# A change to a kernel

A Trainium2 kernel in raw Bass. Each change is traced through the code before it is run; then its result is given, and at the end why.

## The inputs

From the reference program:

~~~python
kernel_name = 'mk_vit_tower_postln_d4_tok_img1024_r4_0de6cd'
~~~

The reference program's inputs, by name, type and shape:

~~~text
x: float32 [32, 3, 96, 96]
L0_tok_W: float32 [256, 768]
L0_tok_b: float32 [256]
L0_tok_cls_token: float32 [1, 1, 256]
L0_tok_pos_embedding: float32 [1, 37, 256]
L0_attn_Wq: float32 [256, 256]
L0_attn_Wk: float32 [256, 256]
L0_attn_Wv: float32 [256, 256]
L0_attn_Wout: float32 [256, 256]
L0_attn_bout: float32 [256]
L0_ffn_Wr: float32 [256, 8]
L0_ffn_Wg: float32 [8, 256, 512]
L0_ffn_Wu: float32 [8, 256, 512]
L0_ffn_Wd: float32 [8, 512, 256]
L1_attn_splat_positions: float32 [64, 256]
L1_attn_splat_log_scales: float32 [64]
L1_attn_splat_amplitudes: float32 [64]
L1_attn_Wv: float32 [256, 256]
L1_attn_Wo: float32 [256, 256]
L1_ffn_w_gate: float32 [16, 256]
L1_ffn_w1_e: float32 [16, 128, 256]
L1_ffn_w3_e: float32 [16, 128, 256]
L1_ffn_w2_e: float32 [16, 256, 128]
L1_ffn_w1_s: float32 [256, 256]
L1_ffn_w3_s: float32 [256, 256]
L1_ffn_w2_s: float32 [256, 256]
L2_attn_Wq: float32 [256, 256]
L2_attn_Wk: float32 [256, 256]
L2_attn_Wv: float32 [256, 256]
L2_attn_Wf1: float32 [256, 32]
L2_attn_Wf2: float32 [32, 512]
L2_attn_Wg1: float32 [256, 32]
L2_attn_Wg2: float32 [32, 256]
L2_attn_Wo: float32 [256, 256]
L2_attn_norm_w: float32 [256]
L2_ffn_w_gate: int32 [768, 256]
L2_ffn_w_up: int32 [768, 256]
L2_ffn_w_down: int32 [256, 768]
L3_attn_Wqkv_w: float32 [768, 256]
L3_attn_Wqkv_b: float32 [768]
L3_attn_conv_w: float32 [256, 256, 3]
L3_attn_conv_b: float32 [256]
L3_attn_out_w: float32 [256, 256]
L3_attn_out_b: float32 [256]
L3_ffn_r1_w: float32 [128, 262]
L3_ffn_r1_b: float32 [128]
L3_ffn_r2_w: float32 [32, 128]
L3_ffn_w_up: float32 [32, 1024, 256]
L3_ffn_w_down: float32 [32, 256, 512]
L3_ffn_a_up: float32 [16, 256, 256]
L3_ffn_a_down: float32 [16, 256, 128]
~~~

## The kernel

This version passes the check below. Parts that the changes do not touch are left out, as marked.

~~~python
from contextlib import ExitStack
import numpy as np
import concourse.bass as bass
from concourse import mybir
F32 = mybir.dt.float32
I32 = mybir.dt.int32
U32 = mybir.dt.uint32
ALU = mybir.AluOpType
ACT = mybir.ActivationFunctionType
AX = mybir.AxisListType.X
P = 128
B = 32
T = 37
SP = 64
D = 256
KD = D // P
NG = 4
GI = B // NG
GN = GI * T
NT = B * T
# ... lines 21 to 31 left out
NJ = sum(b * n for _, b, n, _ in BLOCKS) + T % 2
NR = sum(max(0, min(b, T - c)) for _, b, _, _ in BLOCKS for c in range(b, T, 2 * b)) + T
LN_EPS = 1e-5
CONST = {}
def build_constants():
# ... lines 37 to 54 left out
    both = lambda f: np.stack([valid & f(*x) for x in lefts], 1)
    parts["left"] = both(lambda lv, j, c: (t > j) & (t < c))
    parts["pick_left"] = both(lambda lv, j, c: t == j)
    parts["right"] = np.stack([valid & (t >= c) & (t <= t_) for lv, t_, c in rights], 1)
    parts["pick_right"] = np.stack([valid & (t == t_) for lv, t_, c in rights], 1)
    parts["head_mean"] = (r[:, None] // 32 == r[None, :] // 32) / 32.0
    parts["pair_mask"] = mask
    parts["head_rows"] = r[:, None] // HD == np.arange(8)[None, :]
    parts["pair_rows"] = r[:, None] // SP == np.arange(2 * HD)[None, :] // HD
    parts["not_before"] = -1.0 * (r[:, None] >= r[None, :])
    parts["slot_base"] = np.broadcast_to(SP * np.arange(32), (P, 32))
    parts["tail"] = np.stack([r < B * T % P, -3.0 * (r >= B * T % P)], 1)
    parts["tril4"] = np.broadcast_to((np.arange(4)[None, :] < np.arange(4)[:, None]).reshape(1, 16), (P, 16))
    at = 0
    out = []
    for name, a in parts.items():
        a = np.asarray(a, np.float32)
# ... lines 72 to 74 left out
    return np.ascontiguousarray(np.concatenate(out, 1))
CONSTS = build_constants()
def bcast(ap, at, n):
    dims = list(ap.ap)
    return bass.AP(ap.tensor, ap.offset, dims[:at + 1] + [[0, n]] + dims[at + 1:])
def tower(nc, inp, out, scratch):
    ctx = ExitStack()
    with ctx:
        def sb(name, shape, dt=F32):
            return ctx.enter_context(nc.sbuf_tensor(name, shape, dt))
        def sem(name):
            return ctx.enter_context(nc.semaphore(name))
        hP = sb("hP", [P, KD, B, SP])
        acc = sb("acc", [P, KD, NT])
        xc = sb("xc", [P, KD, NT])
        rs = sb("rs", [P, NT])
        aT = sb("aT", [P, KD, B, CP])
        ring = sb("ring", [P, 2, RING])
        cst = sb("cst", [P, CONSTS.shape[1]])
        wA = sb("wA", [P, WA])
        arena = sb("arena", [P, AR])
        spare = sb("spare", [P, SPARE])
        zcol = sb("zcol", [P, 1])
        epscol = sb("epscol", [P, 1])
        PS = ctx.enter_context(nc.psum_tensor("PS", [P, 8, 512], F32))
# ... lines 100 to 112 left out
        def hpair(k, p):
            return hP[:, k, 2 * p:2 * p + 2, :].rearrange("q a t -> q (a t)")
# ... lines 115 to 120 left out
        pads_zeroed = sem("pads_zeroed")
# ... lines 122 to 141 left out
        def block_before(eng, n):
            eng.wait_ge(h_ready, NG * (n + 1))
        NH = B // 4
        RES_END = {0: NH, 2: NH + NG, 4: NH + 2 * NG, 6: 2 * NH + 2 * NG}
        def ln_pe(layer):
            pe = nc.tensor
            if layer % 2:
                pe.wait_ge(ffn_acc, FFN_END[layer])
            else:
                pe.wait_ge(res_ready, RES_END[layer])
            for g in range(NG):
                for k in range(KD):
                    mm = pe.matmul(PS[:, g, 0:GN], const("mean"), acc[:, k, g * GN:(g + 1) * GN],
                                   start=(k == 0), stop=(k == KD - 1))
                mm.then_inc(mean_ready, 1)
            for g in range(NG):
                pe.wait_ge(sq_ready, NG * layer + g + 1)
                for k in range(KD):
                    mm = pe.matmul(PS[:, NG + g, 0:GN], const("mean"), acc[:, k, g * GN:(g + 1) * GN],
                                   start=(k == 0), stop=(k == KD - 1))
                mm.then_inc(var_ready, 1)
        def ln_dve(layer):
            v = nc.vector
            for g in range(NG):
                n = NG * layer + g + 1
                sl = slice(g * GN, (g + 1) * GN)
                v.wait_ge(mean_ready, n)
                v.tensor_tensor(xc[:, :, sl], acc[:, :, sl], bcast(PS[:, g, 0:GN], 0, KD),
                                ALU.subtract).then_inc(xc_ready, 1)
            for g in range(NG):
                n = NG * layer + g + 1
                sl = slice(g * GN, (g + 1) * GN)
                v.wait_ge(xc_ready, n)
                v.wait_ge(rstd_ready, n)
                for k in range(KD):
                    ins = v.tensor_tensor(hgroup(k, g), compact(xc[:, k, sl]), compact(rs[:, sl]), ALU.mult)
                ins.then_inc(h_ready, 1)
        def ln_act(layer):
            a = nc.scalar
            for g in range(NG):
                n = NG * layer + g + 1
                sl = slice(g * GN, (g + 1) * GN)
                a.wait_ge(xc_ready, n)
                a.activation(acc[:, :, sl], xc[:, :, sl], ACT.Square).then_inc(sq_ready, 1)
            for g in range(NG):
                n = NG * layer + g + 1
                sl = slice(g * GN, (g + 1) * GN)
                a.wait_ge(var_ready, n)
                ins = a.activation(rs[:, sl], PS[:, NG + g, 0:GN], ACT.Ln, bias=epscol[:, 0:1])
            act_then(ins)
            for g in range(NG):
                sl = slice(g * GN, (g + 1) * GN)
                a.activation(rs[:, sl], rs[:, sl], ACT.Exp, scale=-0.5).then_inc(rstd_ready, 1)
        def per(ap, n):
            return bass.AP(ap.tensor, ap.offset, list(ap.ap) + [[0, n]])
        def start_sync():
            nc.sync.dma_start(cst[:, :], inp["consts"]).then_inc(cst_loaded, 16)
        def start_pool():
            pool = nc.gpsimd
            pool.memset(hP[:, :, :, :], 0.0).then_inc(pads_zeroed, 1)
# ... lines 202 to 212 stand in the diff
        tok_side = tw(2 * (T + 2)).rearrange("q (k n) -> q k n", k=2)
        tok_pos = arena[:, 4 * 6 * GT:4 * 6 * GT + 2 * T].rearrange("q (k n) -> q k n", k=2)
        tok_x = arena[:, 0:4 * 6 * GT].rearrange("q (g k n) -> q g k n", g=4, k=6)
        x_loaded = [sem(f"x_loaded{g}") for g in range(NG)]
        tok_ready = sem("tok_ready")
        def tok_sync():
            sp = nc.sync
            sp.dma_start(wA[:, 0:6 * D + 2 * (T + 2)], inp["tok_w"]).then_inc(wA_loaded, 16)
            for g in range(NG):
                sp.dma_start(tok_x[:, g].rearrange("q k n -> q (k n)"), inp["patches"][g]).then_inc(x_loaded[g], 16)
# ... lines 223 to 258 left out
        def project_dve(bias):
            v = nc.vector
            for g in range(NG):
                proj_count["n"] += 1
                v.wait_ge(proj_ready, proj_count["n"])
                for c in range(KD):
                    ins = v.scalar_tensor_tensor(out=compact(acc[:, c, g * GN:(g + 1) * GN]),
# ... lines 266 to 268 left out
        HN = 4 * T
        ma = carve(arena, AR)
        q_s = ma(2 * NT).rearrange("q (c n) -> q c n", c=2)
# ... lines 272 to 311 left out
        CHUNK, CHUNK_BANK, CHUNK_PREV, CHUNK_READ = {}, {}, {}, {}
        for m in range(2):
# ... lines 314 to 323 left out
            for (kind, j), bank in zip(keys, banks):
# ... lines 325 to 327 left out
                CHUNK_BANK[key] = bank
                CHUNK_PREV[key] = last.get(bank)
                last[bank] = key
# ... lines 331 to 334 left out
                else:
                    CHUNK_READ[key] = (heads_read, 1 + sum(s is heads_read for s, _ in CHUNK_READ.values()))
        PROLOGUE_LAST = {4: ("v", 1), 5: ("k", 2), 6: ("q", 2)}
        def await_read(eng, m, kind, j):
            s, n = CHUNK_READ[m, kind, j]
            eng.wait_ge(s, n)
        def await_keys(eng, m, j):
            eng.wait_ge(keys_spread, m * NH + j + 1)
# ... lines 343 to 355 left out
        def attention_pe(m, wq, wk, wv, wo, conv):
# ... lines 357 to 361 left out
            def heads(kind, j, w):
                bank = begin(kind, j)
# ... lines 364 to 368 left out
            def value_rows(j):
                bank = begin("v", j)
# ... lines 371 to 377 left out
            def convolve(j):
                bank = begin("c", j)
# ... lines 380 to 387 left out
            def project(j):
                bank = begin("o", j)
# ... lines 390 to 467 left out
        def attention_act(m, bias):
# ... lines 469 to 472 left out
            def evacuate_turned(n):
# ... lines 474 to 476 left out
                src = PS[:, 4:6, :].rearrange("q b (m i t) -> q (b m) i t", m=4, i=2)
                a.activation(pt_s, src[:, :, :, 0:T], ACT.Copy).then_inc(pt_ready, 1)
            def evacuate_heads(kind, j):
                key = (m, kind, j)
                a.wait_ge(chunk_ready, CHUNK[key] + 1)
                src = PS[:, CHUNK_BANK[key], 0:2 * HN].rearrange("q (c i t) -> q c i t", c=2, i=4)
# ... lines 483 to 489 left out
                if bias is None:
                    a.activation(dst, src, ACT.Identity, bias=zcol[:, 0:1], scale=scale).then_inc(heads_read, 1)
                else:
                    a.activation(dst[:, 0], src[:, 0], ACT.Identity, bias=bias[:, b:b + 1], scale=scale)
                    a.activation(dst[:, 1], src[:, 1], ACT.Identity, bias=bias[:, b + 1:b + 2],
# ... lines 495 to 526 left out
        def attention_dve(m, vbias, obias):
            v = nc.vector
            def shift(n):
                src = PS[:, 2 * (n % 2):2 * (n % 2) + 2, 0:8 * T].rearrange("q b (h j) -> q b h j", h=8)
# ... lines 531 to 535 left out
                if m:
                    dve_then(v.tensor_tensor(dst.rearrange("q (b h) j -> q b h j", b=2), src,
# ... lines 538 to 540 left out
                else:
                    dve_then(v.tensor_reduce(mx.rearrange("q (b h) -> q b h", b=2), src, AX, ALU.max))
                    v.tensor_tensor(dst.rearrange("q (b h) j -> q b h j", b=2), src,
# ... lines 544 to 565 left out
            def residual(j):
                v.wait_ge(chunk_ready, CHUNK[m, "o", j] + 1)
                for c in range(KD):
                    ins = v.scalar_tensor_tensor(out=acc[:, c, j * HN:(j + 1) * HN].rearrange("q (i t) -> q i t", i=4),
# ... lines 570 to 603 left out
        a0_wv = w0(512).rearrange("q (k n) -> q k n", k=2)
        a0_wo = w0(512).rearrange("q (k n) -> q k n", k=2)
        a0_b = w0(2)
        attn0_loaded = sem("attn0_loaded")
        rows_cleared = sem("rows_cleared")
        def block0_loads():
# ... lines 610 to 616 stand in the diff
            block_before(nc.tensor, 0)
            nc.tensor.wait_ge(attn0_loaded, 16)
            attention_pe(0, a0_wq, a0_wk, a0_wv, a0_wo, None)
            ln_pe(0)
        def block0_act():
            block_before(nc.scalar, 0)
            attention_act(0, None)
            ln_act(0)
        def block0_dve():
            block_before(nc.vector, 0)
            nc.vector.wait_ge(attn0_loaded, 16)
            attention_dve(0, None, a0_b)
            ln_dve(0)
# ... lines 630 to 632 left out
        tmp = fa(4 * GN).rearrange("q (s c n) -> q s c n", s=2, c=2)
        cb = fa(2 * NT).rearrange("q (s n) -> q s n", s=2)
        FA = fa.at
        ffn_up = sem("ffn_up")
        ffn_sg = sem("ffn_sg")
        ffn_hid = sem("ffn_hid")
        ffn_down = sem("ffn_down")
        ffn_out = sem("ffn_out")
        ffn_acc = sem("ffn_acc")
        ring_full = [sem(f"ring_full{i}") for i in range(2)]
# ... lines 643 to 648 stand in the diff
            FFN_STEP[n], FFN_OG[n], FFN_RING[n], FFN_CB[n] = count
            count[0] += e * NG * u
            count[1] += e * NG
            count[2] += e // 2 if w else 0
            count[3] += e // 2 if w else 0
            FFN_END[n] = count[1]
# ... lines 655 to 657 left out
        def ffn_loop(eng, n, body):
            body(0, True)
            if FFN[n][0] > 2:
                with eng.Fori(1, FFN[n][0] // 2) as i:
                    body(i, False)
        def ffn_sync(n, wait_combine):
            sp = nc.sync
            E, U, w, r = FFN[n]
# ... lines 666 to 690 stand in the diff
            S = len(order)
            def body(i, first):
                base = FFN_STEP[n] + i * S
                ogs = FFN_OG[n] + i * 2 * NG
                def out_product(x, step, ogs):
                    s, g, u = order[x]
                    pe.wait_ge(ffn_hid, step + 1)
                    if u == 0 and not (isinstance(ogs, int) and ogs + s * NG + g < 2):
                        pe.wait_ge(ffn_out, ogs + s * NG + g - 1)
                    for c in range(KD):
                        at = u * UNIT + 4 * P + c * P
                        mm = pe.matmul(PS[:, 4 + 2 * (g % 2) + c, 0:GN], ring[:, s, at:at + P], hact[:, x % 2, :],
                                       start=(u == 0), stop=(u == U - 1))
                    mm.then_inc(ffn_down, 1)
                for x, (s, g, u) in enumerate(order):
                    step = base + x
                    if g == 0 and u == 0:
                        if weights_ready:
                            weights_ready(pe)
                        else:
                            pe.wait_ge(ring_full[s], 16 * (FFN_RING[n] + i + 1))
                    if not (isinstance(step, int) and step < 2):
                        pe.wait_ge(ffn_hid, step - 1)
                    for b in range(2):
                        for k in range(KD):
                            at = u * UNIT + (2 * b + k) * P
                            mm = pe.matmul(PS[:, 2 * (x % 2) + b, 0:GN], ring[:, s, at:at + P], hgroup(k, g),
                                           start=(k == 0), stop=(k == KD - 1))
                    mm.then_inc(ffn_up, 1)
                    if x:
# ... lines 721 to 726 stand in the diff
            body.last()
        def ffn_act(n):
            a = nc.scalar
            order = ffn_order(n)
            def body(i, first):
                for x in range(len(order)):
                    step = FFN_STEP[n] + i * len(order) + x
                    a.wait_ge(ffn_up, step + 1)
                    if not (isinstance(step, int) and step < 2):
                        a.wait_ge(ffn_hid, step - 1)
                    a.activation(sg[:, x % 2, :], PS[:, 2 * (x % 2), 0:GN], ACT.Silu).then_inc(ffn_sg, 1)
            ffn_loop(a, n, body)
        def ffn_begin_dve():
            v = nc.vector
# ... lines 741 to 747 stand in the diff
            S = len(order)
            v.wait_ge(acc_begun, (n + 1) // 2)
            def body(i, first):
                def hidden(x):
                    step = FFN_STEP[n] + i * S + x
                    v.wait_ge(ffn_sg, step + 1)
                    if not (isinstance(step, int) and step < 2):
                        v.wait_ge(ffn_down, step - 1)
                    v.tensor_tensor(hact[:, x % 2, :], sg[:, x % 2, :], PS[:, 2 * (x % 2) + 1, 0:GN],
                                    ALU.mult).then_inc(ffn_hid, 1)
                def add_output(s, g, i, peeled):
                    og = FFN_OG[n] + i * 2 * NG + s * NG + g
                    sl = slice(g * GN, (g + 1) * GN)
                    v.wait_ge(ffn_down, FFN_STEP[n] + i * S + (s * NG + g + 1) * U)
                    if not (isinstance(og, int) and og < 2):
                        v.wait_ge(ffn_acc, og - 1)
                    src = PS[:, 4 + 2 * (g % 2):6 + 2 * (g % 2), 0:GN]
                    if r is None:
                        if s:
                            v.wait_ge(ffn_acc, og - 3)
                        v.tensor_tensor(tmp[:, g % 2], src, acc[:, :, sl], ALU.add).then_inc(ffn_out, 1)
# ... lines 769 to 790 stand in the diff
            steps["dve"] += 1
# ... lines 792 to 806 stand in the diff
        gate_loaded = sem("gate_loaded")
        gate_ready = sem("gate_ready")
        gate_shifted = sem("gate_shifted")
        gate_exp = sem("gate_exp")
        comb_ready = sem("comb_ready")
        combT_ready = sem("combT_ready")
        combT_copied = sem("combT_copied")
        comb_stored = sem("comb_stored")
        ga = carve(arena, AR)
        ga(FA)
        g_lg, g_gt, g_eq, g_pre, g_sel, g_rst, g_e, g_c = [ga(256) for _ in range(8)]
        g_m8 = ga(128).rearrange("q (a b) -> q a b", b=8)
        g_room, g_sum, g_rec = ga(64), ga(64), ga(64)
# ... lines 820 to 830 stand in the diff
            pe = nc.tensor
            pe.wait_ge(comb_ready, c + 1)
            for p in range(NP):
                mm = pe.transpose(PS[0:E, p // 4, (p % 4) * P:(p % 4 + 1) * P], tile3(g_c, E)[:, p, :], ident)
            mm.then_inc(combT_ready, 1)
        def combine_dve(c, E):
            v = nc.vector
            v.wait_ge(combT_ready, c + 1)
            src = PS[0:E, 0:4, :].rearrange("q b (a t) -> q (b a) t", t=SP)[:, :, 0:T]
            v.tensor_copy(g_T[0:E].rearrange("q (a t) -> q a t", t=T), src).then_inc(combT_copied, 1)
        def combine_sync(c, E):
            nc.sync.wait_ge(combT_copied, c + 1)
            nc.sync.dma_start(scratch[c, 0:E, :], g_T[0:E]).then_inc(comb_stored, 16)
            nc.sync.wait_ge(comb_stored, 16 * (c + 1))
        g0_w = gate_w[:, 0:16].rearrange("q (k e) -> q k e", k=2)
        g1_w = gate_w[:, 16:48].rearrange("q (k e) -> q k e", k=2)
        def block1_sync():
            nc.sync.dma_start(gate_w[:, :], inp["gates"]).then_inc(gate_loaded, 16)
            ffn_sync(1, lambda sp: combine_sync(0, 8))
        def block1_pe():
            block_before(nc.tensor, 1)
            nc.tensor.wait_ge(gate_loaded, 16)
            logits_pe(g0_w, 8)
            combine_pe(0, 8)
            nc.tensor.wait_ge(combT_copied, 1)
            ffn_pe(1)
            ln_pe(1)
        def block1_act():
            a = nc.scalar
            block_before(a, 1)
            a.wait_ge(gate_shifted, 1)
            a.activation(tile3(g_e, 8), tile3(g_e, 8), ACT.Exp).then_inc(gate_exp, 1)
            ffn_act(1)
            ln_act(1)
        def block1_dve():
            v = nc.vector
            block_before(v, 1)
            ffn_begin_dve()
            v.wait_ge(gate_ready, 1)
            lg, gt, eq, pre, sel, rst, e, c = [tile3(x, 8) for x in (g_lg, g_gt, g_eq, g_pre, g_sel, g_rst, g_e, g_c)]
            dve_then(v.tensor_copy(lg, PS[:, 0, 0:128].rearrange("q (a b) -> q a b", b=8)))
            choose_dve(lg, 16, 8, 2, sel, (g_m8, gt, eq, pre, g_room[:, 0:16]), rst)
            v.tensor_tensor(e, lg, per(g_m8[:, :, 0], 8), ALU.subtract).then_inc(gate_shifted, 1)
            v.wait_ge(gate_exp, 1)
            dve_then(v.tensor_tensor(c, e, sel, ALU.mult))
# ... lines 876 to 879 left out
            ffn_dve(1)
            ln_dve(1)
# ... lines 882 to 889 left out
        sp_sq = s2(2 * NT).rearrange("q (k n) -> q k n", k=2)
        sp_raw = s2(NT)
# ... lines 892 to 918 left out
        def block2_pe():
            pe = nc.tensor
            block_before(pe, 2)
# ... lines 922 to 931 left out
            for p in range(NP):
                if p >= 4:
                    pe.wait_ge(sp_v_evac, p - 3)
                for k in range(KD):
                    mm = pe.matmul(PS[:, 4 + p % 4, 0:D], hpair(k, p), sp_wv[:, k, :], start=(k == 0), stop=(k == 1))
# ... lines 937 to 976 left out
        def block2_act():
            a = nc.scalar
            block_before(a, 2)
# ... lines 980 to 985 left out
            for g in range(NG):
                a.wait_ge(sp_d2_ready, g + 1)
                sl = slice(g * GN, (g + 1) * GN)
                a.activation(sp_raw[0:S2, sl], sp_raw[0:S2, sl], ACT.Exp, scale=sp_col[0:S2, 3:4]).then_inc(sp_exp_ready, 1)
# ... lines 990 to 995 left out
        def block2_dve():
            v = nc.vector
            block_before(v, 2)
# ... lines 999 to 1036 left out
                if p >= 2:
                    v.wait_ge(sp_u_ready, p - 1)
                v.tensor_copy(sp_cb[0:S2, p % 2], per(sp_c[0:S2, 2 * p:2 * p + 2], P)).then_inc(sp_c_ready, 1)
                if p >= 2:
                    out_rows_of(p - 2)
            out_rows_of(NP - 2)
# ... lines 1043 to 1076 stand in the diff
            s4 = g_e.rearrange("q (a b) -> q a b", b=4)
            t1, gs = g_gt[:, 0:64], g_room
            dve_then(v.tensor_tensor(gs, s4[:, :, 0], s4[:, :, 1], ALU.add))
# ... lines 1080 to 1108 stand in the diff
        gs_w1 = w4(2 * M).rearrange("q (k n) -> q k n", k=2)
        gs_nw = w4(2)
        gs_wo = w4(2 * D).rearrange("q (k n) -> q k n", k=2)
        gs_w2 = w4(H8 * M)
        gs_RT = w4(2 * 4 * NR).rearrange("q (i c n) -> q i c n", i=2, c=4)
        gs_R = w4(2 * 4 * NR).rearrange("q (c i n) -> q c i n", i=2, c=4)
# ... lines 1115 to 1119 left out
        gs_q, gs_k = [s4_(2 * NT).rearrange("q (p c i t) -> q p c i t", p=NP, c=2, i=2) for _ in range(2)]
        gs_v = s4_(NP * D).rearrange("q (p n) -> q p n", p=NP)
        gs_lf, gs_s = [s4_(8 * 512).rearrange("q (x n) -> q x n", x=8) for _ in range(2)]
        gs_L = s4_(4 * 512).rearrange("q (s i n) -> q s i n", s=2, i=2)
        gs_qv = s4_(512)
        gs_A = carve(acc[:, :, :].rearrange("q k n -> q (k n)"), KD * NT)(16 * NR).rearrange(
            "q (i b c t) -> q i b c t", i=2, b=4, c=2)
        gs_qx = carve(rs, NT)(2 * 2 * 2 * NR).rearrange("q (s x n) -> q s x n", s=2, x=4)
# ... lines 1128 to 1131 left out
        gs_neg, gs_sum, gs_rec = [sx(8) for _ in range(3)]
        gs_ox = ring[:, 0, 3 * UNIT:3 * UNIT + 4 * NR].rearrange("q (x n) -> q x n", x=4)
        gs_out = ring[:, 1, 3 * UNIT:3 * UNIT + 4 * T].rearrange("q (x t) -> q x t", x=4)
        gs_rms = arena[:, 0:2 * NT].rearrange("q (c n) -> q c n", c=2)
        gs_sq = arena[:, 2 * NT:4 * NT].rearrange("q (c n) -> q c n", c=2)
# ... lines 1137 to 1166 left out
        def half(i):
            return slice(i * SP, (i + 1) * SP)
        def pair_f(x):
            return gs_t12[0:DK, 2 * x:2 * x + 2, :].rearrange("q a t -> q (a t)")
        def block4_pe():
            pe = nc.tensor
            block_before(pe, 4)
            pe.wait_ge(wA_loaded, 48 + 32)
            n = 0
            for g in range(NG):
# ... lines 1177 to 1192 left out
                for p in range(4 * g, 4 * g + 4):
                    if p >= 4:
                        pe.wait_ge(gs_v_evac, p - 3)
                    for k in range(KD):
                        mm = pe.matmul(PS[:, 4 + p % 4, 0:D], hpair(k, p), gs_wv[:, k, :], start=(k == 0),
# ... lines 1198 to 1210 left out
            def left_decays(n):
                pe.wait_ge(gs_lf_ready, n // 4 + 1)
                pe.wait_ge(gs_a, 2 * n)
                for i in range(2):
                    pe.matmul(PS[0:NJ, 4 + i, :], const("left")[half(i)], gs_lf[half(i), n % 8, :], start=True,
                              stop=True).then_inc(gs_zl, 1)
            def slot_rows(n):
                pe.wait_ge(gs_s_ready, n // 4 + 1)
                pe.wait_ge(gs_r, 2 * n)
                for i in range(2):
                    pe.matmul(PS[0:NJ, 2 + i, :], const("pick_left")[half(i)], gs_s[half(i), n % 8, :], start=True,
# ... lines 1222 to 1234 left out
            def right_decays(n):
                if n:
                    pe.wait_ge(gs_lt, 2 * n)
                for c in range(4):
                    for i in range(2):
                        mm = pe.matmul(PS[:, 6 + i, c * NR:(c + 1) * NR], gs_lf[half(i), n % 8, c * P:(c + 1) * P],
                                       const("right")[half(i)], start=True, stop=True, skip_group_check=True)
                        if c == 3:
                            mm.then_inc(gs_zr, 1)
            def slots(p):
# ... lines 1245 to 1249 left out
                for i in range(2):
                    for h in range(H8):
                        e = h % 2
                        mm = pe.matmul(PS[half(e), 2 + i, (h // 2) * NR:(h // 2 + 1) * NR],
# ... lines 1254 to 1351 left out
        def block4_act():
# ... lines 1353 to 1355 left out
            def log_forget(x):
# ... lines 1357 to 1359 left out
                bank = (5 + x) % 4 if x < 4 else 1
# ... lines 1361 to 1388 left out
            for g in range(NG):
                for c in range(KD):
                    x = 2 * g + c
                    a.wait_ge(gs_zg, x + 1)
                    a.activation(agroup(c, g), compact(PS[:, 2 + x % 2, 0:GN]), ACT.Sigmoid).then_inc(gs_gated, 1)
# ... lines 1394 to 1447 left out
            for g in range(NG):
                a.wait_ge(gs_aT, 4 * g + 4)
                sl = slice(g * GN, (g + 1) * GN)
# ... lines 1451 to 1453 left out
            for g in range(NG):
                a.wait_ge(gs_means, g + 1)
                sl = slice(g * GN, (g + 1) * GN)
                ins = a.activation(gs_rms[:, :, sl], PS[:, 2 * g:2 * g + 2, 0:GN], ACT.Ln, bias=epscol[:, 0:1])
            act_then(ins)
            for g in range(NG):
                sl = slice(g * GN, (g + 1) * GN)
                a.activation(gs_rms[:, :, sl], gs_rms[:, :, sl], ACT.Exp, scale=-0.5).then_inc(gs_rstd, 1)
# ... lines 1462 to 1554 left out
        def block4_dve():
# ... lines 1556 to 1558 left out
            def log_forget(x):
# ... lines 1560 to 1562 left out
                bank = (5 + x) % 4 if x < 4 else 1
                v.tensor_scalar(gs_s[:, x % 8, :], PS[:, bank, :], 0.0, None, ALU.min).then_inc(gs_min, 1)
# ... lines 1565 to 1592 left out
            def pairs(q):
                if q:
                    v.wait_ge(gs_o2, q)
                for i in range(2):
                    v.wait_ge(gs_b, 2 * q + i + 1)
                    src = PS[0:NJ, 4 * i:4 * i + 2, 0:4 * NR].rearrange("q b (h t) -> q b h t", h=4)
                    v.tensor_tensor(gs_B[0:NJ, i], src, bcast(bcast(const("pair_mask")[0:NJ, :], 0, 4), 0, 2),
                                    ALU.mult).then_inc(gs_bm, 1)
            def masked(n):
                v.wait_ge(gs_at, 4 * n + 4)
                v.wait_ge(gs_slots, 2 * n)
                for i in range(2):
                    src = PS[0:NJ, 4:8, 2 * i * NR:2 * (i + 1) * NR].rearrange("q b (c t) -> q b c t", c=2)
# ... lines 1606 to 1639 left out
            for g in range(NG):
                v.wait_ge(gs_rstd, g + 1)
                sl = slice(g * GN, (g + 1) * GN)
# ... lines 1643 to 1651 left out
        def block5_sync():
            nc.sync.wait_ge(ffn_down, FFN_STEP[5])
# ... lines 1654 to 1660 left out
        def block5_pe():
            block_before(nc.tensor, 5)
            ffn_pe(5, lambda pe: pe.wait_ge(dequantized, 2))
# ... lines 1664 to 1709 left out
        NTL = len(TILES)
# ... lines 1711 to 1786 left out
        def block7_sync():
            sp = nc.sync
            sp.wait_ge(h_ready, NG * 6)
            sp.dma_start(wA[:, r7_at:r7_end], inp["router"]).then_inc(gate_loaded, 16)
            for dst, row in ((r1m, 0), (r1z, 5)):
                sp.dma_start(dst, inp["router_stats"][row:row + 1, :].broadcast_to([P, P])).then_inc(gate_loaded, 16)
            sp.dma_start(r1s[0:5, :], inp["router_stats"][0:5, :]).then_inc(gate_loaded, 16)
            def expert_up(x, e):
                src = inp["experts"][bass.ds(e, 1)].rearrange("a q n -> q (a n)")
                sp.dma_start(ex_w[x][:, 0:UPW], src[:, 0:UPW]).then_inc(ex_full[x], 16)
            def expert_down(x, e):
                src = inp["experts"][bass.ds(e, 1)].rearrange("a q n -> q (a n)")
                sp.dma_start(ex_w[x][:, UPW:RING], src[:, UPW:RING]).then_inc(ex_down_full[x], 16)
            def adapter(y, K):
                src = inp["ffn3"][bass.ds(K, 1)].rearrange("a q n -> q (a n)")
                sp.dma_start(ad_w[:, y, :], src).then_inc(ad_full[y], 16)
            sp.wait_ge(ffn_down, FFN_STEPS)
# ... lines 1804 to 1808 left out
            sp.wait_ge(res_ready, RES_END[6])
# ... lines 1810 to 1812 left out
            sp.wait_ge(rows_scattered, 16 * 2 * NTL)
            src = inp["rows"].rearrange("(j q) d -> q j d", q=P)
            for x in range(4):
                sp.dma_start(xg[:, 4 * x:4 * x + 4], src[:, 4 * x:4 * x + 4]).then_inc(xg_loaded[x], 16)
            def pair_up(y, K):
                sp.wait_ge(ex_up, K - 1)
                for b in range(2):
                    expert_up(2 * y + b, 2 * K + b)
            def pair_down(y, K):
                sp.wait_ge(ex_down, 2 * K - 2)
# ... lines 1823 to 1826 left out
            def store_rows(y, J):
                sp.wait_ge(ex_out, J + 1)
                sp.dma_start(inp["yrows"][bass.ds(J * P, P), :], ye[:, y, :]).then_inc(ye_stored[y], 16)
# ... lines 1830 to 1841 left out
            for h, tiles in enumerate(HALVES):
                sp.wait_ge(router_dve, ROUTER["out%d" % h])
                full = [i for i, n in tiles if n == P]
                rws = out_rows[full[0] * P:(full[-1] + 1) * P, :].rearrange("(i q) d -> q i d", q=P)
                sp.dma_start(rws, X[:, full[0]:full[-1] + 1]).then_inc(all_stored, 16)
                for i, n in tiles:
                    if n < P:
                        sp.dma_start(out_rows[i * P:i * P + n, :], X[0:n, i, :]).then_inc(all_stored, 16)
            sp.wait_ge(all_stored, 16 * 3)
        def flat(banks, n):
            return [(b, min(512, n - 512 * j)) for j, b in enumerate(banks)]
        def block7_pe():
# ... lines 1854 to 1865 left out
            for g in range(NG):
                sl = slice(g * GN, (g + 1) * GN)
# ... lines 1868 to 1876 left out
            for g in range(NG):
                sl = slice(g * GN, (g + 1) * GN)
                pe.matmul(PS[:, 4 + g, 0:GN], r1s[0:5, :], statT[0:5, sl], start=False, stop=True).then_inc(r_h1p, 1)
# ... lines 1880 to 1953 left out
            def body(i, first):
                for y in range(2):
                    J = 2 * i + y
# ... lines 1957 to 1969 left out
        def block7_act():
# ... lines 1971 to 1992 left out
            def body(i, first):
                for y in range(2):
                    J = 2 * i + y
# ... lines 1996 to 2012 left out
        def block7_pool():
# ... lines 2014 to 2022 left out
            def body(i, first):
                for y in range(2):
                    J = 2 * i + y
                    if not first:
                        po.wait_ge(ad_up, J - 1)
                    src = xe[:, bass.ds(po.snap(J * D) if not first else J * D, D)]
                    po.tensor_copy(ex_x[:, y].rearrange("q k n -> q (k n)"), src).then_inc(ex_x_ready, 1)
# ... lines 2030 to 2041 left out
        def block7_dve():
# ... lines 2043 to 2086 left out
            pr, score, weight, sel, gt, eq, pre, rst, t8, kept, slot, rank = small
# ... lines 2088 to 2105 left out
            S = lambda x: x[0:E7]
# ... lines 2107 to 2123 left out
            before = [PS[:, 5 + j, 0:NTL * E7].rearrange("q (e i) -> q e i", i=NTL) for j in range(2)]
            dve_then(v.tensor_scalar(room7, PS[:, 7, 0:E7], -1.0, float(CAP), ALU.mult, ALU.add))
            v.tensor_tensor(turned(pre), before[1], per(room7, NTL), ALU.is_lt)
            dve_then(v.tensor_tensor(turned(slot), before[1], per(room7, NTL), ALU.min))
            v.tensor_tensor(eq, eq, pre, ALU.mult)
            dve_then(v.tensor_tensor(turned(slot), turned(slot), before[0], ALU.add))
            v.tensor_tensor(slot, slot, bcast(const("slot_base"), 0, NTL), ALU.add)
            dve_then(v.tensor_tensor(turned(kept), turned(eq), marks[:, 0], ALU.add))
            flat2 = lambda x: x.rearrange("q i e -> q (i e)")
            dve_then(v.tensor_tensor_scan(flat2(rank), flat2(rst), flat2(kept), 0.0, ALU.mult, ALU.add))
            v.tensor_reduce(c7[:, 0, :], kept, AX, ALU.add)
            dve_then(v.tensor_tensor(rank, rank, kept, ALU.mult))
            for k in range(2):
                v.scalar_tensor_tensor(out=gt, in0=rank, scalar=k + 1.0, in1=slot, op0=ALU.is_equal, op1=ALU.mult)
                dve_then(v.scalar_tensor_tensor(out=t8, in0=rank, scalar=k + 1.0, in1=weight, op0=ALU.is_equal,
                                                op1=ALU.mult))
                v.tensor_reduce(c7[:, 1 + k, :], gt, AX, ALU.add)
# ... lines 2141 to 2147 left out
            def evacuate(y, J):
                v.wait_ge(ex_down, 2 * J + 2)
                if not isinstance(J, int):
# ... lines 2151 to 2154 left out
            def body(i, first):
                for y in range(2):
                    J = 2 * i + y
                    v.wait_ge(ex_sg_ready, J + 1)
                    if not first:
# ... lines 2160 to 2162 left out
                    if not first:
# ... lines 2164 to 2167 left out
                    if y or not first:
# ... lines 2169 to 2197 left out
        def _(sp):
# ... lines 2199 to 2209 left out
        def _(pool):
# ... lines 2211 to 2217 left out
        def _(pe):
# ... lines 2219 to 2229 left out
        def _(act):
# ... lines 2231 to 2240 left out
        def _(dve):
# ... lines 2242 to 2251 left out
def rows(w):
    k = w.shape[0] // P
    return w.reshape(k, P, w.shape[1]).transpose(1, 0, 2).reshape(P, -1)
def columns(b):
    return b.reshape(-1, P).T
def units(wg, wu, wd):
    e, _, f = wg.shape
    u = f // P
    g = wg.reshape(e, KD, P, u, P).transpose(0, 2, 3, 1, 4).reshape(e, P, u, KD * P)
    p = wu.reshape(e, KD, P, u, P).transpose(0, 2, 3, 1, 4).reshape(e, P, u, KD * P)
    d = wd.reshape(e, u, P, D).transpose(0, 2, 1, 3)
    return np.concatenate([g, p, d], 3).reshape(e, P, u * UNIT)
def lay_out(i):
    t = lambda w: np.swapaxes(w, -1, -2)
    a = {"consts": CONSTS}
    x = i["x"].reshape(NG, GI, 3, 6, 16, 6, 16).transpose(0, 2, 4, 6, 1, 3, 5).reshape(NG, 6, P, -1)
    a["patches"] = x.transpose(0, 2, 1, 3).reshape(NG, P, -1)
    side = np.concatenate([i["L0_tok_pos_embedding"][0], i["L0_tok_b"][None], i["L0_tok_cls_token"][0]])
    a["tok_w"] = np.concatenate([rows(t(i["L0_tok_W"])), rows(t(side))], 1)
    a["attn0"] = np.concatenate([rows(t(i["L0_attn_Wq"])), rows(t(i["L0_attn_Wk"])), rows(t(i["L0_attn_Wv"])), rows(t(i["L0_attn_Wout"])), columns(i["L0_attn_bout"])], 1)
    a["gates"] = np.concatenate([rows(i["L0_ffn_Wr"]), rows(t(i["L1_ffn_w_gate"]))], 1)
    a["ffn0"] = units(i["L0_ffn_Wg"], i["L0_ffn_Wu"], i["L0_ffn_Wd"])
    a["splat"] = np.concatenate([rows(t(i["L1_attn_splat_positions"])), rows(i["L1_attn_Wv"]), rows(i["L1_attn_Wo"])], 1)
# ... lines 2275 to 2283 stand in the diff
    a["slots_2"] = np.concatenate([i["L2_attn_Wf2"], np.pad(i["L2_attn_Wg2"], ((0, 0), (0, D)))], 0)
    a["ffn2"] = units(t(i["L2_ffn_w_gate"])[None], t(i["L2_ffn_w_up"])[None], t(i["L2_ffn_w_down"])[None])[0]
    w, b = i["L3_attn_Wqkv_w"], i["L3_attn_Wqkv_b"]
    conv = i["L3_attn_conv_w"]
    a["attn3"] = np.concatenate(
# ... lines 2289 to 2292 left out
    up = t(i["L3_ffn_w_up"]).reshape(32, KD, P, 1024).transpose(0, 2, 1, 3).reshape(32, P, -1)
    down = t(i["L3_ffn_w_down"]).reshape(32, 4, P, D).transpose(0, 2, 1, 3).reshape(32, P, -1)
    a["experts"] = np.concatenate([up, down], 2)
    r1 = t(i["L3_ffn_r1_w"])
    a["router"] = np.concatenate([rows(r1[0:D]), t(i["L3_ffn_r2_w"]), i["L3_ffn_r1_b"][:, None]], 1)
    a["router_stats"] = r1[D:]
    gate, upper = np.split(t(i["L3_ffn_a_up"]), 2, axis=-1)
    a["ffn3"] = units(gate, upper, t(i["L3_ffn_a_down"]))
    return {k: np.ascontiguousarray(v) for k, v in a.items()}
def kernel(**inputs):
    import concourse.bacc as bacc
    from concourse.bass_utils import run_bass_kernel_spmd
    arrays = {f"in_{k}": v for k, v in lay_out({k: np.asarray(v) for k, v in inputs.items()}).items()}
    nc = bacc.Bacc("TRN2", target_bir_lowering=False, num_devices=1)
    inp = {k[3:]: nc.dram_tensor(k, v.shape, mybir.dt.from_np(v.dtype), kind="ExternalInput").ap()
           for k, v in arrays.items()}
    out = nc.dram_tensor("out", (B, T, D), F32, kind="ExternalOutput").ap()
    scratch = nc.dram_tensor("scratch", (3, 32, NT), F32, kind="Internal").ap()
    for name in ("rows", "yrows"):
        inp[name] = nc.dram_tensor(name, (16 * P, D), F32, kind="Internal").ap()
    tower(nc, inp, out, scratch)
    r = run_bass_kernel_spmd(nc, [arrays], core_ids=[0])
    return r.results[0]["out"]
~~~

## The check

Each version is built for the chip and then run in the instruction-level simulator with its race detector on. The run must end, and the outputs must be finite and agree with the reference within bounds. A version can fail by a data race, a semaphore race, a deadlock, NaN or inf, wrong values, a read of memory that it has not written, or a refusal by the build. The simulator fills memory that was never written with NaN and refuses most reads of bytes that still belong to an earlier tile.

## Change 1, to the kernel above

~~~diff
--- before.py
+++ after.py
@@ -202,11 +202,10 @@
             pool.memset(aT[:, :, :, :], 0.0).then_inc(pads_zeroed, 1)
             pool.memset(zcol[:, :], 0.0).then_inc(pads_zeroed, 1)
             pool.memset(epscol[:, :], LN_EPS).then_inc(pads_zeroed, 1)
-            pool.memset(one_rows[:, :], 1.0).then_inc(pads_zeroed, 1)
             attention_pads_pool()
         def start_engine(eng):
             eng.wait_ge(cst_loaded, 16)
-            eng.wait_ge(pads_zeroed, 5)
+            eng.wait_ge(pads_zeroed, 4)
         GT = GI * (T - 1)
         tw = carve(wA, WA)
         tok_w = tw(6 * D).rearrange("q (k n) -> q k n", k=6)
@@ -610,7 +609,7 @@
             clear = aT[:, :, :, :].rearrange("q k a t -> q (k a t)")[:, 0:8 * D]
             cleared = inp["rows"].rearrange("(x q y) d -> x q (y d)", x=2, q=P)
             nc.sync.dma_start(wA[:, tw.at:w0.at], inp["attn0"]).then_inc(attn0_loaded, 16)
-            nc.sync.wait_ge(pads_zeroed, 5)
+            nc.sync.wait_ge(pads_zeroed, 4)
             for x in range(2):
                 nc.sync.dma_start(cleared[x], clear).then_inc(rows_cleared, 16)
         def block0_pe():
@@ -643,6 +642,7 @@
         cb_full = [sem(f"cb_full{i}") for i in range(2)]
         acc_begun = sem("acc_begun")
         FFN = {1: (8, 4, "ffn0", 0), 3: (18, 1, "ffn1", 1), 5: (2, 3, None, None)}
+        SHARED = {3: 2}
         FFN_STEP, FFN_OG, FFN_RING, FFN_CB, FFN_END = {}, {}, {}, {}, {}
         count = [0, 0, 0, 0]
         for n, (e, u, w, r) in FFN.items():
@@ -666,25 +666,30 @@
             S = 2 * NG * U
             def weights(i, s):
                 if n > 1 or not isinstance(i, int):
-                    before = FFN_STEP[n] if isinstance(i, int) else FFN_STEP[n] + i * S - S + (s + 1) * NG * U
+                    before = FFN_STEP[n] if isinstance(i, int) and i == 0 else FFN_STEP[n] + i * S - S + (s + 1) * NG * U
                     sp.wait_ge(ffn_down, before)
                 src = inp[w][bass.ds(2 * i + s, 1)].rearrange("a q n -> q (a n)")
                 sp.dma_start(ring[:, s, 0:U * UNIT], src).then_inc(ring_full[s], 16)
             def combine(i, s):
                 if not isinstance(i, int):
                     sp.wait_ge(ffn_out, FFN_OG[n] + i * 2 * NG - 2 * NG + (s + 1) * NG)
-                row = scratch[r, bass.ds(2 * i + s, 1), :]
+                row = scratch[r, bass.ds(2 * i + s - SHARED.get(n, 0), 1), :]
                 sp.dma_start(cb[:, s, :], row.broadcast_to([P, NT])).then_inc(cb_full[s], 16)
             for s in range(2):
                 weights(0, s)
+            begun = 1
+            if n in SHARED:
+                begun = 2
+                for s in range(2):
+                    weights(1, s)
             wait_combine(sp)
             for s in range(2):
-                combine(0, s)
-            with sp.Fori(1, E // 2) as i:
+                combine(begun - 1, s)
+            with sp.Fori(begun, E // 2) as i:
                 for s in range(2):
                     weights(i, s)
                     combine(i, s)
-        def ffn_pe(n, weights_ready=None):
+        def ffn_pe(n, weights_ready=None, first_steps_done=None):
             pe = nc.tensor
             U = FFN[n][1]
             order = ffn_order(n)
@@ -721,6 +726,9 @@
                         out_product(x - 1, step - 1, ogs)
                     elif not first:
                         out_product(S - 1, step - 1, ogs - 2 * NG)
+                if first and first_steps_done:
+                    pe.wait_ge(ffn_hid, base + S)
+                    first_steps_done()
                 body.last = lambda: out_product(S - 1, FFN_STEP[n] + FFN[n][0] // 2 * S - 1,
                                                 FFN_END[n] - 2 * NG)
             ffn_loop(pe, n, body)
@@ -741,7 +749,7 @@
             for k in range(KD):
                 ins = v.tensor_copy(acc[:, k, :].rearrange("q (a t) -> q a t", t=T), hP[:, k, :, 0:T])
             ins.then_inc(acc_begun, 1)
-        def ffn_dve(n):
+        def ffn_dve(n, beside=iter(())):
             v = nc.vector
             E, U, w, r = FFN[n]
             order = ffn_order(n)
@@ -769,22 +777,36 @@
                         v.wait_ge(ffn_out, og + 1)
                         v.tensor_copy(acc[:, :, sl], tmp[:, g % 2]).then_inc(ffn_acc, 1)
                         return
+                    if n in SHARED and peeled:
+                        v.tensor_tensor(acc[:, :, sl], acc[:, :, sl], src, ALU.add).then_inc(ffn_out, 1)
+                        v.wait_ge(ffn_out, og + 1)
+                        v.memset(tmp[:, g % 2, 0, 0:1], 0.0).then_inc(ffn_acc, 1)
+                        return
                     if g == 0:
                         v.wait_ge(cb_full[s], 16 * (FFN_CB[n] + i + 1))
                     v.tensor_tensor(tmp[:, g % 2], src, bcast(cb[:, s, sl], 0, KD), ALU.mult).then_inc(ffn_out, 1)
                     v.wait_ge(ffn_out, og + 1)
                     v.tensor_tensor(acc[:, :, sl], acc[:, :, sl], tmp[:, g % 2], ALU.add).then_inc(ffn_acc, 1)
                 for x, (s, g, u) in enumerate(order):
+                    if first:
+                        next(beside, None)
                     hidden(x)
+                    if first:
+                        next(beside, None)
                     if u == 0:
                         if x:
                             add_output(*order[x - 1][:2], i, first)
                         elif not first:
                             add_output(1, NG - 1, i - 1, False)
+                for _ in beside:
+                    pass
                 body.last = lambda: add_output(1, NG - 1, E // 2 - 1, False)
             ffn_loop(v, n, body)
             body.last()
-        def choose_dve(vals, R, E, k, sel, work, reset, before=None):
+        def choose_dve(*operands):
+            for _ in choose_steps_dve(*operands):
+                pass
+        def choose_steps_dve(vals, R, E, k, sel, work, reset):
             v = nc.vector
             m8, gt, eq, pre, room = work
             v.memset(reset, 1.0).then_inc(dve_step, 1)
@@ -792,15 +814,19 @@
             for i in range(R):
                 ins = v.max(m8[:, i, :], vals[:, i, :])
             dve_then(ins)
+            yield
             dve_then(v.memset(reset[:, :, 0:1], 0.0))
             thr = per(m8[:, :, k - 1], E)
             v.tensor_tensor(eq, vals, thr, ALU.is_equal)
             dve_then(v.tensor_tensor(gt, vals, thr, ALU.is_gt))
+            yield
             v.tensor_tensor_scan(pre.rearrange("q a b -> q (a b)"), reset.rearrange("q a b -> q (a b)"),
                                  eq.rearrange("q a b -> q (a b)"), 0.0, ALU.mult, ALU.add)
             dve_then(v.tensor_reduce(room, gt, AX, ALU.add))
+            yield
             dve_then(v.tensor_scalar(room, room, -1.0, float(k), ALU.mult, ALU.add))
             dve_then(v.tensor_tensor(pre, pre, per(room, E), ALU.is_le))
+            yield
             dve_then(v.tensor_tensor(eq, eq, pre, ALU.mult))
             dve_then(v.tensor_tensor(sel, gt, eq, ALU.add))
         gate_w = sb("gate_w", [P, 48])
@@ -820,11 +846,11 @@
         g_T = ga(NT)
         def tile3(ap, E):
             return ap[:, 0:16 * E].rearrange("q (a b) -> q a b", b=E)
-        def logits_pe(w, E):
+        def logits_pe(w, E, bank=0):
             pe = nc.tensor
             for p in range(NP):
                 for k in range(KD):
-                    mm = pe.matmul(PS[:, 0, p * E:(p + 1) * E], hpair(k, p), w[:, k, :], start=(k == 0),
+                    mm = pe.matmul(PS[:, bank, p * E:(p + 1) * E], hpair(k, p), w[:, k, :], start=(k == 0),
                                    stop=(k == KD - 1))
             mm.then_inc(gate_ready, 1)
         def combine_pe(c, E):
@@ -1043,34 +1069,37 @@
             out_rows_of(NP - 1)
             project_dve([zcol[:, 0:1]] * 2)
             ln_dve(2)
-        one_rows = sb("one_rows", [2, NT])
-        one_stored = sem("one_stored")
         def block3_pool():
-            nc.gpsimd.wait_ge(pads_zeroed, 5)
-            nc.gpsimd.dma_start(scratch[1, 16:18, :], one_rows[:, :]).then_inc(one_stored, 16)
+            block_before(nc.gpsimd, 3)
+            for s in range(2):
+                nc.gpsimd.memset(cb[:, s, :], 1.0).then_inc(cb_full[s], 16)
         def block3_sync():
-            def combined(sp):
-                combine_sync(1, 16)
-                sp.wait_ge(one_stored, 16)
-            ffn_sync(3, combined)
+            ffn_sync(3, lambda sp: combine_sync(1, 16))
         def block3_pe():
-            block_before(nc.tensor, 3)
-            logits_pe(g1_w, 16)
-            combine_pe(1, 16)
-            nc.tensor.wait_ge(combT_copied, 2)
-            ffn_pe(3)
+            pe = nc.tensor
+            block_before(pe, 3)
+            logits_pe(g1_w, 16, 7)
+            pe.wait_ge(gate_exp, 2)
+            def turn_combine():
+                combine_pe(1, 16)
+                pe.wait_ge(combT_copied, 2)
+            ffn_pe(3, first_steps_done=turn_combine)
             ln_pe(3)
         def block3_act():
             a = nc.scalar
             block_before(a, 3)
             a.wait_ge(gate_ready, 2)
-            a.activation(g_e, PS[:, 0, 0:256], ACT.Sigmoid).then_inc(gate_exp, 1)
+            a.activation(g_e, PS[:, 7, 0:256], ACT.Sigmoid).then_inc(gate_exp, 1)
             ffn_act(3)
             ln_act(3)
         def block3_dve():
             v = nc.vector
             block_before(v, 3)
             ffn_begin_dve()
+            ffn_dve(3, gate3_dve())
+            ln_dve(3)
+        def gate3_dve():
+            v = nc.vector
             v.wait_ge(gate_exp, 2)
             E = 16
             sc, gt, eq, pre, sel, rst, c, mk = [tile3(x, E) for x in (g_e, g_gt, g_eq, g_pre, g_sel, g_rst, g_c, g_lg)]
@@ -1080,29 +1109,36 @@
             for x, y in ((0, 2), (0, 3), (1, 2), (1, 3), (2, 3)):
                 dve_then(v.tensor_tensor(t1, s4[:, :, x], s4[:, :, y], ALU.add))
                 dve_then(v.tensor_tensor(gs, gs, t1, ALU.max))
+                if x == 1:
+                    yield
+            yield
             g3 = gs.rearrange("q (p g) -> q p g", g=4)
             other = bass.AP(g3.tensor, g3.offset, [g3.ap[0], g3.ap[1], [0, 4], g3.ap[2]])
             own = per(g3, 4)
             cmp4 = lambda x: x[:, 0:256].rearrange("q (p g o) -> q p g o", g=4, o=4)
             v.tensor_tensor(cmp4(g_eq), other, own, ALU.is_equal)
             dve_then(v.tensor_tensor(cmp4(g_pre), other, own, ALU.is_gt))
+            yield
             dve_then(v.tensor_tensor(tile3(g_eq, 16), tile3(g_eq, 16), bcast(const("tril4"), 0, 16), ALU.mult))
             dve_then(v.tensor_tensor(g_pre, g_pre, g_eq, ALU.add))
+            yield
             dve_then(v.tensor_reduce(g_sum, g_pre.rearrange("q (a b) -> q a b", b=4), AX, ALU.add))
             dve_then(v.tensor_scalar(g_sum, g_sum, 2.0, None, ALU.is_lt))
             dve_then(v.tensor_scalar(g_rec, g_sum, 2.0, -2.0, ALU.mult, ALU.add))
             m4 = g_lg.rearrange("q (a b) -> q a b", b=4)
+            yield
             dve_then(v.tensor_tensor(m4, s4, per(g_sum, 4), ALU.mult))
             dve_then(v.tensor_tensor(m4, m4, per(g_rec, 4), ALU.add))
-            choose_dve(mk, 16, E, 4, sel, (g_m8, gt, eq, pre, g_room[:, 0:16]), rst)
+            yield
+            yield from choose_steps_dve(mk, 16, E, 4, sel, (g_m8, gt, eq, pre, g_room[:, 0:16]), rst)
             dve_then(v.tensor_tensor(c, sc, sel, ALU.mult))
             dve_then(v.tensor_reduce(g_sum[:, 0:16], c, AX, ALU.add))
+            yield
             dve_then(v.tensor_scalar(g_sum[:, 0:16], g_sum[:, 0:16], 1e-6, None, ALU.add))
             dve_then(v.reciprocal(g_rec[:, 0:16], g_sum[:, 0:16]))
             v.tensor_tensor(c, c, per(g_rec[:, 0:16], E), ALU.mult).then_inc(comb_ready, 1)
+            yield
             combine_dve(1, 16)
-            ffn_dve(3)
-            ln_dve(3)
         H8, M, DK = 8, 64, 32
         w4 = carve(wA, WA)
         gs_wq, gs_wk, gs_wv = [w4(2 * D).rearrange("q (k n) -> q k n", k=2) for _ in range(3)]
@@ -2275,9 +2311,9 @@
     a["splat_side"] = np.concatenate([i["L1_attn_splat_positions"], i["L1_attn_splat_log_scales"][:, None],
                                       i["L1_attn_splat_amplitudes"][:, None]], 1)
     half = lambda w: t(w).reshape(D, 2, P).transpose(1, 0, 2)
-    a["ffn1"] = units(np.concatenate([t(i["L1_ffn_w1_e"]), half(i["L1_ffn_w1_s"])]),
-                      np.concatenate([t(i["L1_ffn_w3_e"]), half(i["L1_ffn_w3_s"])]),
-                      np.concatenate([t(i["L1_ffn_w2_e"]), t(i["L1_ffn_w2_s"]).reshape(2, P, D)]))
+    a["ffn1"] = units(np.concatenate([half(i["L1_ffn_w1_s"]), t(i["L1_ffn_w1_e"])]),
+                      np.concatenate([half(i["L1_ffn_w3_s"]), t(i["L1_ffn_w3_e"])]),
+                      np.concatenate([t(i["L1_ffn_w2_s"]).reshape(2, P, D), t(i["L1_ffn_w2_e"])]))
     a["slots"] = np.concatenate([rows(i["L2_attn_Wq"]), rows(i["L2_attn_Wk"]), rows(i["L2_attn_Wv"]),
                                  rows(np.concatenate([i["L2_attn_Wf1"], i["L2_attn_Wg1"]], 1)),
                                  columns(i["L2_attn_norm_w"]), rows(i["L2_attn_Wo"])], 1)
~~~

### Trace

1. Hunks in order.
   - The `one_rows` memset goes, and `pads_zeroed` waits drop from 5 to 4 (`start_engine`, `block0_loads`).
   - `SHARED = {3: 2}` is added.
   - `ffn_sync`: `weights` gets a wait for `i == 1`, the scratch row shifts by 2, and block 3 starts with `begun = 2`. Touches `ring`, `cb`, `cb_full`.
   - `ffn_pe`: a `first_steps_done` call after the first body.
   - `ffn_dve`: a generator `beside`, and a peeled add straight into `acc` without `cb`.
   - `choose_dve` becomes a generator wrapper.
   - `logits_pe` takes a bank (7 for block 3).
   - `block3_pool` memsets `cb` to 1.0 and increments `cb_full[s]` by 16. Block 3's gate moves beside its FFN.
   - `ffn1` puts the two shared halves first.

2. `pads_zeroed`: the printed increments left are hP, aT, zcol and epscol, which is 4. The removed memset was the fifth and the waits agree. Its other reader, the `block3_pool` DMA, is removed too. Closed.

3. Expert order and rows. E = 18 and Fori runs i = 2..8 on the sync queue. Trip 0 holds experts 0 and 1, the shared halves. For i = 1 the row is 2+s-2 = 0, 1; for i = 2 it is 2, 3; for i = 8 it is 14, 15. That covers the 16 routed experts, and `lay_out` agrees. Closed.

4. Could `weights(1, s)` before `wait_combine` deadlock? U = 1 and S = 8. `before` is FFN_STEP+4 for s = 0 and FFN_STEP+8 for s = 1. The eighth product of trip 0 is issued by PE in trip 1 at x = 0: `elif not first: out_product(S - 1, ...)`. PE gets there after `ffn_hid >= base + 8` and `combT_copied >= 2`, then `ring_full[0]` for i = 1, which needs only FFN_STEP+4. `combT_copied` comes from DVE's `combine_dve`, not from the sync queue. DVE drains the generator after hidden(7), whose `ffn_down` requirement is step-1, that is 6 products; PE has issued 7. No cycle.

5. Do the transposes overwrite live PSUM? `combine_pe` writes banks 0..3, which the up products use. `pe.wait_ge(ffn_hid, base + S)` means all eight hidden products have read them; Silu reads precede those through `ffn_sg`. The next up product follows `combT_copied >= 2`. Logits sit in bank 7, and out products into banks 6 and 7 come after `pe.wait_ge(gate_exp, 2)`, which follows ACT's read of bank 7. Closed.

6. The generator's buffers. g_* begin at FA, past `tmp` and `cb`, so FFN steps do not overlap them. The gate's last `comb_ready` precedes PE's transpose. Pieces between yields end in `dve_then`, apart from final increments that are themselves waited on. Closed.

7. The peeled add: `acc += src`, then `ffn_out`, then a tiny memset raising `ffn_acc`. For s = 1 the accumulation of the same group is four og later, and DVE has already waited `ffn_out` for that earlier add. Counts remain one `ffn_out` and one `ffn_acc` per og. Closed.

8. Which peeled outputs does trip 0 cover? For x = 1..7 it adds `order[x - 1]`, i.e. og 0..6 if the order is s then g (`ffn_order` is left out, but the explicit `add_output(1, NG - 1, ...)` confirms the last one). Output 7, s = 1, g = 3 of the shared pair, is done in trip 1 by `add_output(1, NG - 1, i - 1, False)`. There `peeled` is False, so it takes `v.tensor_tensor(tmp[:, g % 2], src, bcast(cb[:, s, sl], 0, KD), ALU.mult)` and reads `cb[:, 1, 3*GN:4*GN]`. That explains the ones that Pool writes.

9. Is that read ordered after Pool's memset? The only wait on `cb_full` is `if g == 0: v.wait_ge(cb_full[s], ...)`, and g = 3 here. In trip 0 the peeled path returns before that line. In trip 1 this read comes at x = 0, before add_output(0, 0, i) at x = 1. So DVE has made no `cb_full` wait in block 3 at this point. The waits on the way are `ffn_sg`, `ffn_down`, `ffn_acc`, `gate_exp` and `combT_ready`, and DVE's own `h_ready`, `acc_begun`, `ffn_out` and `dve_step`; they come from ACT, PE and DVE. PE's `ring_full` comes from sync. None of these derives from Pool after `block_before(nc.gpsimd, 3)`. The memset and the read are unordered.

10. Is it ordered before the DMA that refills `cb[:, 1]`? `combine(begun - 1, s)` is `combine(1, s)`; the integer makes `if not isinstance(i, int)` skip the `ffn_out` wait. Sync has waited for `ffn_down` = FFN_STEP+8, `combT_copied` = 2 and `comb_stored`. `ffn_down` +8 only says PE finished the product that DVE is about to read. Nothing makes the DMA wait for DVE's multiply: that would need `ffn_out` = FFN_OG+8. In time the store's completion gives DVE a head start, but there is no order. Unordered read and write.

11. Is the DMA ordered after the memset? Sync never waits on `cb_full`, nor on any Pool increment in block 3. The memset writes `cb[:, s]` for both s and the DMA writes the same bytes. A third unordered pair, and it needs no particular schedule. The Trainium skill's overview page says engines run in parallel and unsynced access to the same memory is a hazard.

12. `cb_full` values: FFN_CB[3] = 4, so 64 after block 1, 80 with Pool, 96 with the first DMA. Trip 1 waits 16*(4+1+1) = 96, which needs both increments, and later DMAs wait for `ffn_out`. The two increments come from unordered queues, but no wait is set at 80. The skill's overview gives compute semaphores a step of 1, whereas the memset increments by 16; whether the builder objects is not shown. This is a lesser concern.

13. Weighing. The arithmetic looks right and timing would probably give right values, but three accesses of `cb` in block 3 (Pool memset, DVE's deferred multiply, sync DMA) have no connecting wait on any schedule. A detector that follows semaphores should report a data race on `cb`; a semaphore race on `cb_full` is second.

Verdict before the run: it fails with a data race (chance of passing: 6 in 100).

### Result

The version deadlocked.

~~~text
DeadlockException: Deadlock detected!
simulate(): machine quiescent with 8 timeline(s) still parked — deadlock:
  Core 0: PE waits for DVE, DVE waits for PE.
  The program has branches, so an instruction said to be still to come may never run.
  Core 0: PE is stuck at I-3574 (EventSemaphore, just before kernel.py:860): ffn_hid (Sem135) is 135 and must be >= 136. DVE I-11105 (TensorTensor, kernel.py:764) would add 1, but comes 5 instructions after I-11097, where DVE is stuck; 32 more instructions would add to it.
  Core 0: DVE is stuck at I-11097 (TensorCopy, kernel.py:866): combT_ready (Sem149) is 1 and must be >= 2. PE I-3590 (Matmult, kernel.py:860) would add 1, but comes 16 instructions after I-3574, where PE is stuck.
  Core 0: SP is stuck at I-123 (DMACopy, kernel.py:672): ffn_down (Sem136) is 135 and must be >= 136. PE I-3622 (Matmult, kernel.py:707) would add 1, but comes 28 instructions after I-3574, where PE is stuck; 32 more instructions would add to it.
  Core 0: PL is stuck at I-362 (TensorScalarPtr, kernel.py:1695): int_loaded (Sem214) is 0 and must be >= 32. SP I-188 (DMACopy, kernel.py:1691) would add 16, but comes 22 instructions after I-123, where SP is stuck; 1 more instruction would add to it.
  Core 0: ACT is stuck at I-8823 (RegisterAlu, just before kernel.py:745): ffn_up (Sem133) is 136 and must be >= 137. PE I-3610 (Matmult, kernel.py:722) would add 1, but comes 24 instructions after I-3574, where PE is stuck; 31 more instructions would add to it.
~~~

## Trying a fix

PE stands at `pe.wait_ge(ffn_hid, base + S)`, 128 + 8 = 136, with 135. DVE owes that eighth increment in hidden(7), but is in `combine_dve`, waiting for `combT_ready` 2, which PE's transposes raise after its wait. `gate3_dve` has 13 yields: `if x == 1: yield` fires twice, six follow before or in the scan stages' first half, and the rest up to `comb_ready` make 13. So the 14th `next`, after hidden(6), enters `combine_dve`; the change's placing of it in the generator is the fault. It must follow hidden(7) whatever the number of yields, so it moves behind the drain. Steps 9 to 11 also leave `cb` unordered; DVE gets a `cb_full` wait, and the sync queue `cb_full` and `ffn_out` waits, since the cure lets the run reach those accesses.

~~~diff
--- before.py
+++ after.py
@@ -672,5 +672,7 @@
                 sp.dma_start(ring[:, s, 0:U * UNIT], src).then_inc(ring_full[s], 16)
             def combine(i, s):
-                if not isinstance(i, int):
+                if isinstance(i, int) and i:
+                    sp.wait_ge(cb_full[s], 16 * (FFN_CB[n] + i))
+                if not isinstance(i, int) or i:
                     sp.wait_ge(ffn_out, FFN_OG[n] + i * 2 * NG - 2 * NG + (s + 1) * NG)
                 row = scratch[r, bass.ds(2 * i + s - SHARED.get(n, 0), 1), :]
@@ -750,5 +752,5 @@
                 ins = v.tensor_copy(acc[:, k, :].rearrange("q (a t) -> q a t", t=T), hP[:, k, :, 0:T])
             ins.then_inc(acc_begun, 1)
-        def ffn_dve(n, beside=iter(())):
+        def ffn_dve(n, beside=iter(()), first_steps_done=None):
             v = nc.vector
             E, U, w, r = FFN[n]
@@ -801,4 +803,8 @@
                 for _ in beside:
                     pass
+                if first and first_steps_done:
+                    first_steps_done()
+                if first and n in SHARED:
+                    v.wait_ge(cb_full[1], 16 * (FFN_CB[n] + 1))
                 body.last = lambda: add_output(1, NG - 1, E // 2 - 1, False)
             ffn_loop(v, n, body)
@@ -1097,5 +1103,5 @@
             block_before(v, 3)
             ffn_begin_dve()
-            ffn_dve(3, gate3_dve())
+            ffn_dve(3, gate3_dve(), lambda: combine_dve(1, 16))
             ln_dve(3)
         def gate3_dve():
@@ -1138,6 +1144,4 @@
             dve_then(v.reciprocal(g_rec[:, 0:16], g_sum[:, 0:16]))
             v.tensor_tensor(c, c, per(g_rec[:, 0:16], E), ALU.mult).then_inc(comb_ready, 1)
-            yield
-            combine_dve(1, 16)
         H8, M, DK = 8, 64, 32
         w4 = carve(wA, WA)
~~~

DVE now gives all eight hidden products before waiting for the transposes, so PE reaches 136. For `cb`, Pool's 80 precedes both the deferred read and the refills, and the refill of slot 1 waits for `FFN_OG[3] + 8`, which DVE reaches in trip 1 without that refill. The refills' counts to 96 follow the waits at 80. The risk lies in left-out arena layout or a further race in the interleaved gate work; moderate against good odds. Chance of passing: 80 in 100.

The patched version passed the check.

The run passed and confirms the two mends only together; the patched version was not run on a chip. The patch cures the cycle and orders `cb`. The copy in `combine_dve` now comes after all eight hidden products of the first body, and the refill of `cb[:, 1]` waits for DVE's multiply. "six follow before or in the scan stages' first half" miscounts: after the two `x == 1` yields come five in `gate3_dve`, four in `choose_steps_dve` and two more.

## Why change 1 failed

A blocking wait inside interleaved work must not stand ahead of an increment that its own signaller still needs before it can give the awaited signal; this follows from the code and the message. Before the change, DVE finished `combine_dve(1, 16)` before `ffn_dve(3)` began, and PE turned the combine before `ffn_pe(3)`, so neither wait lay inside the loop.

The `cb` fault has its own rule: where several queues use one buffer, each write must be ordered, by a wait or a chain of waits, against the other queues' earlier and later reads and writes of the same bytes. A chip would hang on the first fault too: the Trainium skill's page on debugging hangs lists an unsatisfiable set of semaphore waits as a cause.

The trace in hindsight. Step 4 is wrong: "DVE drains the generator after hidden(7)", and so is its "No cycle". It treated the `for _ in beside` loop as the place where `combine_dve` runs and never counted resumes. The first body offers 16 resumes, 15 of them ahead of `hidden(7)`, and the 14th already enters `combine_dve`, so the cycle shows before any run. Step 6 looked at the yields only for `dve_then`.

Steps 9 to 11 found something else, and the code bears it out: Pool's memset, DVE's deferred multiply and the sync queue's refill of `cb` had no order. The run stopped before that multiply and refill, so no run shown reports this race. In the patched version DVE waits for 80 on `cb_full[1]` ahead of the multiply. The sync queue waits for 80 on `cb_full[s]` before each first refill, and for `ffn_out` = 32 + 8 = 40 before that of `cb[:, 1]`.

Step 13 took the race as the outcome and named no deadlock, although the deadlock is certain on every schedule. Its "timing would probably give right values" is false as well, because the failing version cannot end.

To carry over. When work is interleaved through a generator, count its yields against the resumes and find between which steps of the loop each blocking wait runs. Then check that no engine needed to satisfy that wait is itself waiting for an increment that the blocked engine makes only in a later step, be it in the same trip or a later one.
